# A change to a kernel

A Trainium2 kernel in Tile for eight cores. Each change is traced through the code before it is run; then its result is given, and at the end why.

## The inputs

From the reference program:

~~~python
kernel_name = 'mk_hybrid_d1_jaxref_r8_0e3858'
~~~

The reference program's inputs, by name, type and shape, before any split over the cores:

~~~text
L0_attn_a_hidden_states: bfloat16 [4, 1024, 128]
L0_attn_a_Wq: bfloat16 [128, 128]
L0_attn_a_bq: bfloat16 [128]
L0_attn_a_Wk: bfloat16 [128, 128]
L0_attn_a_bk: bfloat16 [128]
L0_attn_a_Wv: bfloat16 [128, 128]
L0_attn_a_bv: bfloat16 [128]
L0_attn_a_Wo: bfloat16 [128, 128]
L0_attn_a_bo: bfloat16 [128]
L0_attn_b_Wq: bfloat16 [128, 128]
L0_attn_b_bq: bfloat16 [128]
L0_attn_b_Wk: bfloat16 [128, 128]
L0_attn_b_bk: bfloat16 [128]
L0_attn_b_Wv: bfloat16 [128, 128]
L0_attn_b_bv: bfloat16 [128]
L0_attn_b_Wo: bfloat16 [128, 128]
L0_attn_b_bo: bfloat16 [128]
L0_ffn_gate_w: bfloat16 [32, 128]
L0_ffn_gate_bias: bfloat16 [32]
L0_ffn_expert_gate: bfloat16 [32, 64, 128]
L0_ffn_expert_up: bfloat16 [32, 64, 128]
L0_ffn_expert_down: bfloat16 [32, 128, 64]
L0_ffn_shared_gate: bfloat16 [128, 128]
L0_ffn_shared_up: bfloat16 [128, 128]
L0_ffn_shared_down: bfloat16 [128, 128]
~~~

## The kernel

This version passes the check below. Parts that the changes do not touch are left out, as marked.

~~~python
from contextlib import ExitStack
import numpy as np
import ml_dtypes
import concourse.bass as bass
import concourse.tile as tile
from concourse import mybir
from concourse.libnrt import (
    PhysicalAddress,
    get_dma_mask_from_physical,
    logical_to_physical_core_id,
)
from concourse.kernels.custom_comms.operand import DstId, remote_transfer
F32 = mybir.dt.float32
F32R = mybir.dt.float32r
BF16 = mybir.dt.bfloat16
F16 = mybir.dt.float16
I32 = mybir.dt.int32
ACT = mybir.ActivationFunctionType
ALU = mybir.AluOpType
AX = mybir.AxisListType
NC = 8
S, E = 1024, 128
OWN = 512
LH, RH = 25, 9
NK = LH + OWN + RH
QB = 86
NB = 6
SCALE = 8.0 ** -0.5
NEG = -1e30
SAFE = 60.0
def input_shard_spec():
    return {"L0_attn_a_hidden_states": (("core_a", "core_b"), None, None)}
def _block(b):
    nq = min(QB, OWN - QB * b)
    return nq, nq + LH + RH
# ... lines 36 to 48 left out
def _window_table():
    i = (np.arange(2)[:, None, None] * OWN + np.arange(OWN)[None, :, None])
    j = i - LH + np.arange(LH + RH + 1)[None, None, :]
    cs = i // 10 * 10
    ok = ((j >= cs) & (j < np.minimum(cs + 10, S))) | ((j >= i - 25) & (j < cs))
    ok &= (j >= 0) & (j < S)
    return np.where(ok, 0.0, NEG).reshape(2, 8, 64 * (LH + RH + 1)).astype(ml_dtypes.bfloat16)
def _const_f32():
    c = np.zeros((128, 148), np.float32)
    c[:, :128] = np.eye(128)
    for j in range(4):
        c[:, 128 + j] = (np.arange(128) // 8) % 4 == j
    c[:, 132:] = np.arange(128)[:, None] // 8 == np.arange(16)
    return c
def _selector():
    m = np.zeros((32, 16, 128), np.float16)
    for pr in range(16):
        m[2 * pr, pr, 0:64] = 1
        m[2 * pr + 1, pr, 64:128] = 1
    return m.reshape(32, 16 * 128)
def kernel(tc, ins, outs):
    nc = tc.nc
    out = outs[0]
    g = lambda k: ins["L0_" + k]
    V, A, P, T = nc.vector, nc.scalar, nc.gpsimd, nc.tensor
# ... lines 74 to 80 left out
    with (
        nc.allow_low_precision(reason="fp16/bf16 operands with fp32 accumulation"),
        nc.allow_non_contiguous_dma(reason="small bias loads"),
        tc.tile_pool(name="const", bufs=1) as cp,
        tc.tile_pool(name="work", bufs=2) as wp,
        tc.tile_pool(name="big", bufs=1) as bp,
        tc.tile_pool(name="rot3", bufs=3) as rp,
        tc.tile_pool(name="epool", bufs=5) as ep,
        tc.tile_pool(name="dram", bufs=2, space=bass.MemoryType.DRAM) as dp,
        tc.tile_pool(name="ps_s", bufs=3, space=bass.MemoryType.PSUM) as pss,
        tc.tile_pool(name="ps_m", bufs=1, space=bass.MemoryType.PSUM) as psm,
        tc.tile_pool(name="ps_a", bufs=1, space=bass.MemoryType.PSUM) as psa,
        ExitStack() as ctx,
    ):
        xs = bp.tile([128, OWN], F16, name="xs")
        xr = bp.tile([128, OWN], F16, name="xr")
        gas = [bp.tile([128, 8, 2, E], BF16, name=f"ga{hx}") for hx in range(2)]
        ctx.enter_context(tc.manual_schedule())
        xo = cp.tile([128, 4, E], BF16, name="xo")
        nc.sync.dma_start(
            out=xo[:].rearrange("p (h t) e -> p h (t e)", h=2),
            in_=x_in[0, bass.ds(hf * OWN, OWN), :].rearrange("(h p t) e -> p h (t e)", h=2, t=2))
        xh = cp.tile([LH + RH, E], BF16, name="xh")
        cf = cp.tile([128, 148], F32, name="cf")
        nc.scalar.dma_start(out=cf[:], in_=cf_d[:, :])
        nc.scalar.dma_start(out=xh[:], in_=x_in[0, OWN - LH:OWN + RH, :])
        ident = cf[:, 0:128]
        hms = cf[:, 128:132]
        nhalf = cp.tile([128, 8], F32, name="nhalf")
        V.memset(nhalf[:], -0.5)
        idb = cp.tile([128, 128], BF16, name="idb")
        hblk = cp.tile([128, 16], BF16, name="hblk")
        ones = cp.tile([16, 128], F32, name="ones")
        V.memset(ones[:], 1.0)
        consts = cp.tile([128, 2], F32, name="consts")
# ... lines 116 to 121 left out
        def load_w(eng, k):
            w = cp.tile([g(k).shape[0], 128], BF16, name=k + "_n")
            eng.dma_start(out=w[:], in_=g(k)[:, :])
            wn[k] = w
# ... lines 126 to 128 left out
        mk = cp.tile([QB, NB, 128], BF16, name="mk")
# ... lines 130 to 132 left out
        bcol_b = cp.tile([128, 4], BF16, name="bcol_b")
        bcols = ("attn_a_bq", "attn_a_bv", "attn_b_bq", "attn_b_bk")
        nc.sync.dma_start(out=bcol_b[:, 0:1], in_=g(bcols[0])[:].unsqueeze(1))
        brow = cp.tile([128, 3, 128], BF16, name="brow")
        brows = ("attn_a_bo", "attn_b_bo", "attn_b_bv")
        dperm = dp.tile([16, 128, 2, 64], BF16, name="dperm")
# ... lines 139 to 141 left out
        egT = cp.tile([128, 16, 128], BF16, name="egT")
        nc.sync.dma_start_transpose(
            egT[:].rearrange("p e i -> p (e i)"), g("ffn_expert_gate").rearrange("e i h -> (e i) h"))
        euT = cp.tile([128, 16, 128], BF16, name="euT")
        nc.sync.dma_start_transpose(
            euT[:].rearrange("p e i -> p (e i)"), g("ffn_expert_up").rearrange("e i h -> (e i) h"))
        edT = cp.tile([128, 16, 128], BF16, name="edT")
        nc.sync.dma_start_transpose(
            edT[:].rearrange("p e h -> p (e h)"), dperm[:].rearrange("e h s i -> (e h) (s i)"))
        gb_b = cp.tile([128, 32], BF16, name="gb_b")
        sel = cp.tile([32, 16, 128], F16, name="sel_w")
        def late_loads():
            load_w(nc.gpsimd, small[3])
            nc.gpsimd.dma_start(out=bcol_b[:, 1:2], in_=g(bcols[1])[:].unsqueeze(1))
            nc.gpsimd.dma_start(out=brow[:, 0], in_=g(brows[0])[:].unsqueeze(0).to_broadcast([128, 128]))
            for k in small[4:]:
                load_w(nc.gpsimd, k)
            for i, k in list(enumerate(brows))[1:]:
                nc.gpsimd.dma_start(out=brow[:, i], in_=g(k)[:].unsqueeze(0).to_broadcast([128, 128]))
            nc.gpsimd.dma_start(out=gb_b[:], in_=g("ffn_gate_bias")[:].unsqueeze(0).to_broadcast([128, 32]))
            nc.gpsimd.dma_start(out=sel[:].rearrange("e p k -> e (p k)"), in_=sel_d[:, :])
            for i in range(2, 4):
                nc.gpsimd.dma_start(out=bcol_b[:, i:i + 1], in_=g(bcols[i])[:].unsqueeze(1))
        def transpose_w(keys, dts):
            ps = psm.tile([128, 512], F32, name="m")
            pb = ps[:].bitcast(BF16)
            for i, k in enumerate(keys):
                n = g(k).shape[0]
                T.transpose(pb[:, 128 * i:128 * i + n], wn[k][:], idb[:n, :n])
            for i, (k, dt) in enumerate(zip(keys, dts)):
                n = g(k).shape[0]
                w = cp.tile([128, n], dt, name=k)
                V.tensor_copy(w[:], pb[:, 128 * i:128 * i + n])
                wT[k] = w
        def ln_stats(src, n, t):
            st = wp.tile([128, 4, 6], F32, name="ln_st")
            mv = wp.tile([128, 4, 2], F32, name="ln_mv", bufs=4)
            for i in range(t):
                V.bn_stats(st[:n, i], src[:n, i])
            for i in range(t):
                V.bn_aggr(mv[:n, i], st[:n, i])
            rr = wp.tile([128, 4], F32, name="ln_rr", bufs=4)
            P.tensor_scalar(rr[:n, :t], mv[:n, :t, 1], 1e-5, 1.0, ALU.add, ALU.mult)
            P.tensor_tensor(rr[:n, :t], rr[:n, :t], nhalf[:n, :t], ALU.pow)
            return mv, rr
        def ln_apply(dst, src, n, t, mvrr):
            mv, rr = mvrr
            for i in range(t):
                V.tensor_scalar(dst[:n, i], src[:n, i], mv[:n, i, 0:1], rr[:n, i:i + 1],
                                ALU.subtract, ALU.mult)
        def safe_heads(sq_q, sq_k, bank):
            nq, n = len(sq_q), len(sq_q) + len(sq_k)
            ps = bank()
            for i, sq in enumerate((*sq_q, *sq_k)):
                T.matmul(ps[:, 16 * i:16 * i + 16], lhsT=sq, rhs=hblk[:], start=True, stop=True, skip_group_check=True)
            mx = wp.tile([128, 2, 16], F32, name="sh_mx")
            for i, (lo, hi) in enumerate(((0, nq), (nq, n))):
                V.tensor_reduce(mx[:, i], ps[:, 16 * lo:16 * hi].rearrange("p (t h) -> p h t", h=16),
                                axis=AX.X, op=ALU.max)
            yield
            ps = bank()
            for i in range(2):
                T.transpose(ps[0:16, 128 * i:128 * i + 128], mx[:, i], ident)
            m2 = wp.tile([16, 2], F32, name="sh_m2")
            V.tensor_reduce(m2[:], ps[0:16, 0:256].rearrange("h (a t) -> h a t", a=2), axis=AX.X, op=ALU.max)
            ok = wp.tile([16, 1], F32, name="sh_ok")
            V.tensor_scalar(ok[:], m2[:, 0:1], m2[:, 1:2], SAFE * SAFE, ALU.mult, ALU.is_le)
            yield
            ps = bank()
            T.matmul(ps[:, 0:1], lhsT=ones[:], rhs=ok[:], start=True, stop=True)
            bad = wp.tile([128, 1], I32, name="sh_bad")
            V.tensor_scalar(bad[:], ps[:, 0:1], 15.5, None, ALU.is_lt)
            yield bad
        def when(bad):
            v = P.value_load(bad[0:1, 0:1], min_val=0, max_val=1)
            for arm in tc.Switch({mybir.EngineType.Pool: v}, 2):
                if arm == 1:
                    yield
        def gexp(x):
            P.tensor_tensor(x, consts[:, 0:1].unsqueeze(2).to_broadcast(list(x.shape)), x, ALU.pow)
        def ginv(x):
            P.tensor_tensor(x, x, consts[:, 1:2].to_broadcast(list(x.shape)), ALU.pow)
# ... lines 224 to 236 left out
        def strided(a, *dims):
            return bass.AP(a.tensor, a.offset, [a.ap[0], *dims])
        def small_ps():
            return psm.tile([128, 512], F32, name="m")
        def slot_ps():
            return pss.tile([128, 2, 512], F32, name="s")[:, 0]
        def moe_pre(xin, hx, bank=small_ps):
            src = xin[:, 2 * hx:2 * hx + 2]
            st = ln_stats(src, 128, 2)
            yield
            xl = wp.tile([128, 2, E], F32, name="xl_m")
            ln_apply(xl, src, 128, 2, st)
            ps = bank()
            for t in range(2):
                T.transpose(ps[:, 128 * t:128 * t + 128], xl[:, t], ident)
            xT32 = wp.tile([128, 2, 256], F32, name="xT32")[:, 0]
            V.tensor_copy(xT32, ps[:, 0:256])
            xT16 = wp.tile([128, 256], F16, name="xT16")
            A.copy(xT16[:], ps[:, 0:256])
            yield xT16
            pl = bank()
            for t in range(2):
                T.matmul(pl[:, 32 * t:32 * t + 32], lhsT=xT32[:, 128 * t:128 * t + 128], rhs=gw[:],
                         start=True, stop=True, skip_group_check=True)
            th = wp.tile([128, 2, 32], F32, name="th")
            A.activation(th[:].rearrange("p t e -> p (t e)"), pl[:, 0:64], ACT.Tanh, scale=0.5)
            yield
            ch = wp.tile([128, 2, 32], F32, name="ch")
            V.scalar_tensor_tensor(out=ch[:], in0=th[:], scalar=0.5,
                                   in1=gbh[:].unsqueeze(1).to_broadcast([128, 2, 32]), op0=ALU.mult, op1=ALU.add)
            sco = wp.tile([128, 2, 32], F32, name="sco")
            P.tensor_scalar(sco[:], th[:], 0.5, 0.5, ALU.mult, ALU.add)
            mx = wp.tile([128, 2, 4, 8], F32, name="mx")
# ... lines 270 to 272 left out
            gs = wp.tile([128, 2, 8], F32, name="gs")
            V.memset(gs[:], -3e38)
            yield
            V.tensor_tensor(gs[:, :, 0:4].unsqueeze(3), mx[:, :, :, 0:1], mx[:, :, :, 1:2], ALU.add)
            gm = wp.tile([128, 2, 8], F32, name="gm")
            for t in range(2):
                V.max(gm[:, t], gs[:, t])
            gsel = wp.tile([128, 2, 4], F32, name="gsel")
            V.tensor_tensor(gsel[:], gs[:, :, 0:4], gm[:, :, 1:2].to_broadcast([128, 2, 4]), ALU.is_ge)
            mkd = wp.tile([128, 2, 32], F32, name="mkd")
# ... lines 283 to 286 left out
            m8 = wp.tile([128, 2, 8], F32, name="m8")
            rep = wp.tile([128, 2, 32], F32, name="rep")
# ... lines 289 to 292 left out
            wk = wp.tile([128, 2, 32], F32, name="wk")
            sm = wp.tile([128, 2], F32, name="sm")
# ... lines 295 to 299 left out
            for t in range(2):
                V.tensor_scalar(wk[:, t], wk[:, t], sm[:, t:t + 1], None, ALU.mult)
            yield
            pw = bank()
            for t in range(2):
                T.transpose(pw[0:32, 128 * t:128 * t + 128], wk[:, t], ident)
            wTs = wp.tile([32, 256], F16, name="wTs")
            V.tensor_copy(wTs[:], pw[0:32, 0:256])
            yield src, xT16, wTs
        def last(gen):
            for r in gen:
                pass
            return r
        def moe_hidden():
            hw = hw_tile()
            return hw[:, 0:17], hw[:, 17:33]
        def hw_tile():
            return wp.tile([128, 33, 256], F16, name="HW")
        def w_dma(wTs, wB):
            wd = dp.tile([32, 256], F16, name="wd")
            nc.sync.dma_start(out=wd[:], in_=wTs[:])
            for s in range(2):
                nc.sync.dma_start(
                    out=wB[64 * s:64 * s + 64],
                    in_=wd[:].rearrange("(e s) t -> s e t", s=2)[s].unsqueeze(0).to_broadcast([64, 16, 256]))
        def w_pe(wTs, wB, k):
            sc = pss.tile([128, 2, 512], F32, name="s")
            for i in range(4):
                T.matmul(sc[:, i // 2, 256 * (i % 2):256 * (i % 2) + 256], lhsT=sel[:, 4 * k + i], rhs=wTs[:],
                         start=True, stop=True, skip_group_check=True)
            A.copy(wB[:, 4 * k:4 * k + 4].rearrange("p a b -> p (a b)"), sc[:].rearrange("p a b -> p (a b)"))
        def slot_mm(xT16, pp, evac):
            sc = pss.tile([128, 2, 512], F32, name="s")
            n = 2 if pp < 8 else 1
            for kk, (we, ws) in enumerate(((egT, sgT), (euT, suT))):
                for i in range(n):
                    lhsT = we[:, 2 * pp + i] if pp < 8 else ws[:]
                    T.matmul(sc[:, kk, 256 * i:256 * i + 256], lhsT=lhsT, rhs=xT16[:],
                             start=True, stop=True, skip_group_check=True)
            a = wp.tile([128, 512], F16, name="silu", bufs=6)
            A.activation(a[:, 0:256 * n], sc[:, 0, 0:256 * n], ACT.Silu)
            up = sc[:, 1, 0:256 * n]
            if evac:
                ub = wp.tile([128, 512], F16, name="up", bufs=6)
                A.copy(ub[:, 0:256 * n], up)
                up = ub[:, 0:256 * n]
            return a[:, 0:256 * n], up
        def slot_hu(H, pp, au):
            hp = H[:, 2 * pp:2 * pp + au[0].shape[1] // 256].rearrange("p a b -> p (a b)")
            V.tensor_tensor(hp, *au, ALU.mult)
        def moe_mul(eng, H, wB, pp):
            hp = H[:, 2 * pp:2 * pp + 2].rearrange("p a b -> p (a b)")
            eng.tensor_tensor(hp, hp, wB[:, 2 * pp:2 * pp + 2].rearrange("p a b -> p (a b)"), ALU.mult)
        def moe_down(H, acc, prs):
            for pr in prs:
                for t in range(2):
                    T.matmul(acc[:, 128 * t:128 * t + 128], lhsT=H[:, pr, 128 * t:128 * t + 128],
                             rhs=(edT[:, pr] if pr < 16 else sdT[:]),
                             start=(pr == 16 and t == 0), stop=(pr == 15), skip_group_check=True)
        def moe_out(dst, acc, src):
            V.tensor_tensor(dst[:].rearrange("p t e -> p (t e)"), acc[:, 0:256],
                            src.rearrange("p t e -> p (t e)"), ALU.add)
        def step(gen, n=1):
            for _ in range(n):
                r = next(gen, None)
            return r
        xlh = bp.tile([128, 1, E], F32, name="xl_h")
        xl = bp.tile([128, 4, E], F32, name="xl_a")
        st = ln_stats(xo, 128, 4)
        sth = ln_stats(xh[:].unsqueeze(1), LH + RH, 1)
        late_loads()
        V.tensor_copy(idb[:], ident)
        V.tensor_copy(hblk[:], cf[:, 132:148])
        bcol = cp.tile([128, 4], F32, name="bcol")
        bqs = cp.tile([128, 1], F32, name="bqs")
        gbh = cp.tile([128, 32], F32, name="gbh")
        V.tensor_copy(bcol[:, 0:1], bcol_b[:, 0:1])
        transpose_w(small[0:3], [F32] * 3)
        ln_apply(xl, xo, 128, 4, st)
        ln_apply(xlh, xh[:].unsqueeze(1), LH + RH, 1, sth)
        xT = bp.tile([128, NK], F32, name="xT_a")
        pt = pss.tile([128, 2, 512], F32, name="s")
        for t in range(4):
            T.transpose(pt[:, 0, 128 * t:128 * t + 128], xl[:, t], ident)
        T.transpose(pt[:, 1, 0:LH + RH], xlh[:LH + RH, 0], ident[:LH + RH, :LH + RH])
        V.tensor_copy(xT[:, LH:LH + OWN].rearrange("f (h p t) -> f h t p", h=2, t=2),
                      pt[:, 0].rearrange("f (h t p) -> f h t p", h=2, t=2))
        A.copy(xT[:, 0:LH], pt[:, 1, 0:LH])
        A.copy(xT[:, LH + OWN:], pt[:, 1, LH:LH + RH])
        kT = bp.tile([128, NK], F32, name="kT_a")
        pk = pss.tile([128, 2, 512], F32, name="s")
        T.matmul(pk[:, 0], lhsT=wT["attn_a_Wk"][:], rhs=xT[:, 0:512], start=True, stop=True)
        T.matmul(pk[:, 1, 0:NK - 512], lhsT=wT["attn_a_Wk"][:], rhs=xT[:, 512:], start=True, stop=True)
        A.copy(kT[:, 0:512], pk[:, 0])
        A.copy(kT[:, 512:], pk[:, 1, 0:NK - 512])
        sqk = wp.tile([128, NK], BF16, name="sq_b", bufs=3)
        A.activation(sqk[:], kT[:], ACT.Square)
        qm = bp.tile([128, 4, OWN], F32, name="qm_a")
        pq = pss.tile([128, 2, 512], F32, name="s")
        T.matmul(pq[:, 0], lhsT=wT["attn_a_Wq"][:], rhs=xT[:, LH:LH + OWN], start=True, stop=True)
        q32 = bp.tile([128, 4, E], F32, name="x3")[:].rearrange("p t e -> p (t e)")
        V.tensor_scalar(q32, pq[:, 0], bcol[:, 0:1], SCALE, ALU.add, ALU.mult)
        for j in range(4):
            V.tensor_scalar(qm[:, j], q32, hms[:, j:j + 1], None, ALU.mult)
        sqq = wp.tile([128, NK], BF16, name="sq_b", bufs=3)
        A.activation(sqq[:, 0:OWN], q32, ACT.Square)
        vb = bp.tile([128, NB, 16, 10], F32R, name="vb_a")
        on = cp.tile([128, NB, 16, 2], F32, name="ones_a")
        vp = bp.tile([128, 8, 4, 160], F16, name="vp")
# ... lines 409 to 411 left out
        pv = pss.tile([128, 2, 512], F32, name="s")
        for b in range(NB):
            nq, nk = _block(b)
            T.matmul(pv[:nk, b // 4, 128 * (b % 4):128 * (b % 4) + 128], lhsT=xT[:, QB * b:QB * b + nk],
                     rhs=wT["attn_a_Wv"][:], start=True, stop=True, skip_group_check=True)
        for b0, b1, i in ((0, 4, 0), (4, 5, 1), (5, 6, 1)):
            nk = _block(b0)[1]
            c0 = 128 * (b0 % 4)
            V.tensor_copy(vb[:nk, b0:b1, :, 0:8].rearrange("p b h d -> p (b h) d"),
                          pv[:nk, i, c0:c0 + 128 * (b1 - b0)].rearrange("p (h d) -> p h d", d=8))
        oT = bp.tile([128, OWN], F32, name="oT_a")
        pes, os_ = {}, {}
        def a_qk(b):
            nq, nk = _block(b)
            q0 = QB * b
            pes[b] = wp.tile([128, 4, 4 * QB], F32R, name="pe")
            sc = [pss.tile([128, 2, 512], F32, name="s") for _ in range(2)]
            for j in range(4):
                for gg in range(4):
                    T.matmul(sc[gg // 2][:nk, gg % 2, j * nq:(j + 1) * nq],
                             lhsT=kT[32 * gg:32 * gg + 32, q0:q0 + nk],
                             rhs=qm[32 * gg:32 * gg + 32, j, q0:q0 + nq],
                             start=(j == 0), stop=False, skip_group_check=True)
            for gg in range(4):
                T.matmul(sc[gg // 2][:nk, gg % 2, 0:4 * nq], lhsT=mk[:nq, b, 0:nk],
                         rhs=idb[:nq, 0:nq].unsqueeze(1).to_broadcast([nq, 4, nq]),
                         start=False, stop=True, skip_group_check=True)
            for gp in range(2):
                A.activation(pes[b][:nk, 2 * gp:2 * gp + 2, 0:4 * nq], sc[gp][:nk, :, 0:4 * nq], ACT.Exp)
        def a_pv(b, acc=None):
            nq, nk = _block(b)
            if acc is None:
                acc = psa.tile([128, 512], F32, name="a")
            for h in range(16):
                hw = min(16, h + 8)
                T.matmul(acc[:nq, h * 10:hw * 10],
                         lhsT=pes[b][:nk, h // 4, (h % 4) * nq:(h % 4 + 1) * nq],
                         rhs=vb[:nk, b, h:hw, :].rearrange("p h d -> p (h d)"),
                         start=True, stop=True, skip_group_check=True)
            av = acc[:nq, 0:160].rearrange("p (h d) -> p h d", d=10)
            rc = wp.tile([128, 16, 1], F32, name="rc")
            V.reciprocal(rc[:nq], av[:, :, 8:9])
            os_[b] = wp.tile([128, 16, 8], F32, name="o_a")
            V.tensor_tensor(os_[b][:nq], av[:, :, 0:8], rc[:nq].to_broadcast([nq, 16, 8]), ALU.mult)
        def a_tr(b):
            nq, nk = _block(b)
            pt = psm.tile([128, 512], F32, name="m")
            T.transpose(pt[:, 0:nq], os_[b][:nq].rearrange("p h d -> p (h d)"), ident[:nq, :nq])
            V.tensor_scalar(oT[:, QB * b:QB * b + nq], pt[:, 0:nq], bcol[:, 1:2], None, ALU.add)
        def a_exact(bad):
            NW, CK = LH + RH + 1, 64 + LH + RH
            for _ in when(bad):
                qd = dp.tile([128, OWN], F32, name="ax_qd", bufs=1)
                kd = dp.tile([128, NK], F32, name="ax_kd", bufs=1)
                vd = dp.tile([NK, 128], F32, name="ax_vd", bufs=1)
                od = dp.tile([128, OWN], F32, name="ax_od", bufs=1)
# ... lines 468 to 483 left out
                for h in range(16):
# ... lines 485 to 488 left out
                    P.dma_start(out=ka[p].rearrange("c (d j) -> c d j", d=8),
                                in_=bass.AP(kh.tensor, kh.offset, [(64, 8), (NK, 8), (1, CK)]))
                    vh = vd[:, p]
                    P.dma_start(out=va[p].rearrange("c (j d) -> c j d", d=8),
                                in_=bass.AP(vh.tensor, vh.offset, [(64 * 128, 8), (128, CK), (1, 8)]))
                    P.dma_start(out=mw[p, 0:64 * NW], in_=win_d[bass.ds(hf, 1)].rearrange("o c f -> (o c) f"))
                for i0 in (0, 32):
                    def qw(d):
                        return qa[:, 64 * d + i0:64 * d + i0 + 32].unsqueeze(2).to_broadcast([128, 32, NW])
                    def kw(d):
                        return strided(ka[:, CK * d + i0:], (1, 32), (1, NW))
                    P.tensor_tensor(sc, qw(0), kw(0), ALU.mult)
                    for d in range(1, 8):
                        P.tensor_tensor(tm, qw(d), kw(d), ALU.mult)
                        P.tensor_tensor(sc, sc, tm, ALU.add)
                    P.tensor_tensor(sc, sc, mw[:, i0 * NW:(i0 + 32) * NW].rearrange("p (i w) -> p i w", w=NW), ALU.add)
                    P.tensor_copy(tm, sc)
                    fold(tm, NW, tmp=(t1, t2))
# ... lines 507 to 514 left out
                    for d in range(8):
                        P.tensor_tensor(tm, sc, strided(va[:, 8 * i0 + d:], (8, 32), (8, NW)), ALU.mult)
                        fold(tm, NW)
                        P.tensor_copy(oa[:, d, i0:i0 + 32].unsqueeze(2), tm[:, :, 0:1])
                for h in range(16):
                    p = slice(8 * h, 8 * h + 8)
                    P.dma_start(out=od[p].rearrange("d (c i) -> c d i", c=8), in_=oa[p])
                P.dma_start(out=oX[:], in_=od[:])
                P.tensor_tensor(oX[:], oX[:], bcol[:, 1:2].to_broadcast([128, OWN]), ALU.add)
        x1 = bp.tile([128, 4, E], F32, name="x1")
        oX = bp.tile([128, OWN], F32, name="x2")
        P.memset(oX[:], 0.0)
        def a_wo(hx):
            c = slice(256 * hx, 256 * hx + 256)
            V.copy_predicated(oT[:, c], bad[:].to_broadcast([128, 256]), oX[:, c])
            ps = psm.tile([128, 512], F32, name="m")
            for t in range(2):
                lhsT = oT[:].rearrange("f (h p t) -> f h t p", h=2, t=2)[:, hx, t]
                T.matmul(ps[:, 128 * t:128 * t + 128], lhsT=lhsT, rhs=wT["attn_a_Wo"][:],
                         start=True, stop=True, skip_group_check=True)
            V.tensor_tensor(x1[:, 2 * hx:2 * hx + 2].rearrange("p t e -> p (t e)"), ps[:, 0:256],
                            xb[:, 2 * hx:2 * hx + 2].rearrange("p t e -> p (t e)"), ALU.add)
        a_qk(0)
        transpose_w(small[3:4], [F32])
        a_qk(1)
        sh = safe_heads([sqq[:, 128 * i:128 * i + 128] for i in range(4)],
                        [sqk[:, c:c + 128] for c in (0, 128, 256, 384, NK - 128)], small_ps)
        step(sh)
        a_pv(0)
        step(sh)
        xb = bp.tile([128, 4, E], F32, name="xb")
        P.tensor_tensor(xb[:], xo[:], brow[:, 0:1].to_broadcast([128, 4, 128]), ALU.add)
        for b in range(2, NB):
# ... lines 548 to 553 left out
            if b == 5:
                xT0 = step(p0)
            a_pv(b - 1)
            if b == 3:
                transpose_w(small[4:], [F32] + [BF16] * 6 + [F32])
                sgT, suT, sdT, gw = (wT["ffn_" + k] for k in ("shared_gate", "shared_up", "shared_down", "gate_w"))
            if b == 2:
                bad = step(sh)
                a_exact(bad)
            if b == 4:
                a_wo(0)
                p0 = moe_pre(x1, 0)
                step(p0)
        a_pv(NB - 1, slot_ps())
        a_tr(NB - 2)
        step(p0)
        m0 = {8: slot_mm(xT0, 8, True)}
        a_tr(NB - 1)
        a_wo(1)
        step(p0)
        m0[0] = slot_mm(xT0, 0, True)
        cc = ctx.enter_context(tc.collective(
            replica_groups=[list(range(NC))], sems=3, shared_outs=[xr[:], gas[0][:], gas[1][:]]))
        x2 = bp.tile([128, 4, E], F32, name="x2")
        x2b = bp.tile([128, 4, E], F32, name="x2b")
        qb = bp.tile([128, 4, OWN], F16, name="qm_b")
        kb = bp.tile([128, 2, OWN], F16, name="kT_b")
        qs16 = bp.tile([128, OWN], F16, name="qs_b")
        def b_v(si, t0, n, ps):
            V.tensor_tensor(
                vp[:, 4 * si + t0:4 * si + t0 + n].rearrange("p t g (j c) -> p t (g j) c", c=40)[:, :, :, 0:8],
                ps.rearrange("p (t h d) -> p t h d", t=n, d=8),
                brow[:, 2].rearrange("p (h d) -> p h d", d=8).unsqueeze(1).to_broadcast([128, n, 16, 8]), ALU.add)
        def b_own(hx):
            c = slice(256 * hx, 256 * hx + 256)
            P.tensor_tensor(x2b[:, 2 * hx:2 * hx + 2], x2[:, 2 * hx:2 * hx + 2],
                            brow[:, 1:2].to_broadcast([128, 2, 128]), ALU.add)
            st = ln_stats(x2[:, 2 * hx:2 * hx + 2], 128, 2)
            yield
            xl = wp.tile([128, 2, E], F32, name="xl_m")
            ln_apply(xl, x2[:, 2 * hx:2 * hx + 2], 128, 2, st)
            ps = psm.tile([128, 512], F32, name="m")
            for t in range(2):
                T.transpose(ps[:, 128 * t:128 * t + 128], xl[:, t], ident)
            V.tensor_copy(xs[:, c], ps[:, 0:256])
            yield
            ps = pss.tile([128, 2, 512], F32, name="s")
            T.matmul(ps[:, 0, 0:256], lhsT=wT["attn_b_Wq"][:], rhs=xs[:, c], start=True, stop=True, skip_group_check=True)
            T.matmul(ps[:, 1, 0:256], lhsT=wT["attn_b_Wk"][:], rhs=xs[:, c], start=True, stop=True, skip_group_check=True)
            for t in range(2):
                T.matmul(ps[:, 0, 256 + 128 * t:384 + 128 * t], lhsT=xs[:, c][:, 128 * t:128 * t + 128],
                         rhs=wT["attn_b_Wv"][:], start=True, stop=True, skip_group_check=True)
            q16 = qs16[:, c]
            A.activation(q16, ps[:, 0, 0:256], ACT.Identity, bias=bqs[:], scale=SCALE)
            A.activation(kb[:, 0, c], ps[:, 1, 0:256], ACT.Identity, bias=bcol[:, 3:4])
            for j in range(4):
                V.tensor_scalar(qb[:, j, c], q16, hms[:, j:j + 1], None, ALU.mult)
            b_v(0, 2 * hx, 2, ps[:, 0, 256:512])
            yield
        def moe_first(p0, p1, xT0, m0):
            h0, h1 = moe_hidden(), moe_hidden()
            m1 = {}
            def a0(*pps):
                for pp in pps:
                    m0[pp] = slot_mm(xT0, pp, pp in (0, 1, 2, 3, 4, 5))
            def b0(*pps):
                for pp in pps:
                    slot_hu(h0[0], pp, m0[pp])
            step(p1)
            a0(1)
            step(p0)
            xT1 = step(p1)
            b0(8, 0)
            a0(2)
            step(p1)
            w_dma(step(p0)[2], h0[1])
            b0(1)
            a0(3, 4)
            step(p1)
            a0(5)
            step(p1)
            b0(2, 3)
            wTs1 = step(p1)[2]
            a0(6)
            b0(4, 5)
            a0(7)
            b0(6)
            m1[8] = slot_mm(xT1, 8, False)
            b0(7)
            for i in range(8):
                m1[i] = slot_mm(xT1, i, False)
                slot_hu(h1[0], (8, *range(8))[i], m1[(8, *range(8))[i]])
                moe_mul(P if i % 2 == 0 else V, *h0, i)
                if i in (1, 2, 3, 4):
                    w_pe(wTs1, h1[1], i - 1)
                if i >= 4:
                    moe_mul(P if i in (5, 6) else V, *h1, i - 4)
            slot_hu(h1[0], 7, m1[7])
            for i in range(4, 8):
                moe_mul(P if i == 4 else V, *h1, i)
            return h0, h1
        def moe_end(h, src, dst):
            acc = psa.tile([128, 512], F32, name="a")
            moe_down(h[0], acc, (16, *range(16)))
            moe_out(dst, acc, src)
        h0, h1 = moe_first(p0, moe_pre(x1, 1), xT0, m0)
        moe_end(h0, x1[:, 0:2], x2[:, 0:2])
        o0, o1 = b_own(0), b_own(1)
        step(o0)
        moe_end(h1, x1[:, 2:4], x2[:, 2:4])
        step(o1)
        step(o0, 2)
        def send():
            for arm in tc.SwitchCoreId([mybir.EngineType.Pool], n=256):
                dst = logical_to_physical_core_id(arm.logical ^ 1, arm.node_id_4, trn_type="TRN2")
                pa = PhysicalAddress.from_phys(dst)
                mask = get_dma_mask_from_physical(arm.pa.phys, dst)
                cc.remote_dma_fused([remote_transfer(
                    dst_ids=[DstId(rid=pa.rid, pnc=pa.pnc)], dma_engine_mask=mask,
                    remote_sem=cc.sems[0].sem, src=xs[:], dst=xr[:])])
                cc.wait_inc(cc.sems[0], bin(mask).count("1"), acquire=[xr[:]])
        def kv_partner():
            ps = pss.tile([128, 2, 512], F32, name="s")
            T.matmul(ps[:, 0], lhsT=wT["attn_b_Wk"][:], rhs=xr[:], start=True, stop=True)
            for t in range(4):
                T.matmul(ps[:, 1, 128 * t:128 * t + 128], lhsT=xr[:, 128 * t:128 * t + 128],
                         rhs=wT["attn_b_Wv"][:], start=True, stop=True, skip_group_check=True)
            A.activation(kb[:, 1], ps[:, 0], ACT.Identity, bias=bcol[:, 3:4])
            b_v(1, 0, 4, ps[:, 1])
        units = [(qh, kt) for qh in range(2) for kt in range(8)]
        NU = len(units)
        es, ss, dns, pns, oaccs = {}, {}, {}, {}, {}
        x3 = bp.tile([128, 4, E], F32, name="x3")
        def b_scores(qh, kt, p):
            si, t = kt // 4, kt % 4
            sc = [pss.tile([128, 2, 512], F32, name="s") for _ in range(2)]
            for jx in range(2):
                for gg in range(4):
                    T.matmul(sc[gg // 2][:, gg % 2, 256 * jx:256 * jx + 256],
                             lhsT=kb[32 * gg:32 * gg + 32, si, 128 * t:128 * t + 128],
                             rhs=qb[32 * gg:32 * gg + 32, 2 * p + jx, 256 * qh:256 * qh + 256],
                             start=True, stop=True, skip_group_check=True)
            return sc
        def b_pv(acc, pn, kt):
            for j in range(4):
                for gg in range(4):
                    T.matmul(acc[32 * gg:32 * gg + 32, 0:256],
                             lhsT=vp[:, kt, gg, 32 * j:32 * j + 32], rhs=pn[:, j // 2, gg // 2, gg % 2, j % 2],
                             start=(kt == 0 and j == 0), stop=(kt == 7 and j == 3), skip_group_check=True)
        def b_exact(bad):
            for _ in when(bad):
                qd = dp.tile([128, OWN], F16, name="bx_qd", bufs=1)
                kd = dp.tile([32, 128, 32], F16, name="bx_kd", bufs=1)
                vd = dp.tile([S, 128], F16, name="bx_vd", bufs=1)
                od = dp.tile([128, OWN], F32, name="bx_od", bufs=1)
                P.dma_start(out=qd[:], in_=qs16[:])
                for si in range(2):
                    P.dma_start(out=kd[16 * si:16 * si + 16].rearrange("c f j -> f c j"),
                                in_=kb[:, si].rearrange("f (c j) -> f c j", j=32))
                for t in range(8):
                    P.dma_start(out=vd[128 * t:128 * t + 128].rearrange("k (h d) -> k h d", d=8),
                                in_=vp[:, t].rearrange("k g (j c) -> k (g j) c", c=40)[:, :, 0:8])
                qt = wp.tile([128, 4, 128], F16, name="silu", bufs=6)
                o = bp.tile([128, 4, E], F32, name="xb")
                P.memset(o[:], 0.0)
                for f in range(0, 128, 16):
                    for t in range(4):
                        P.dma_start(out=qt[:, t, f:f + 16],
                                    in_=qd[f:f + 16, 128 * t:128 * t + 128].rearrange("f q -> q f"))
                pa, pb = (hw_tile()[:].rearrange("p a b -> p (a b)") for _ in range(2))
                pr, kc, vc = pa[:, 0:8192].bitcast(F32), pb[:, 0:4096], pb[:, 4096:8192]
                sc = wp.tile([128, 4, 4 * QB], F32R, name="pe")[:].rearrange("p a b -> p (a b)").bitcast(F32)[:, 0:1024]
# ... lines 726 to 733 left out
                for c in range(32):
# ... lines 735 to 738 left out
                    for t0 in (0, 2):
                        for t in range(2):
                            P.tensor_tensor(p_fj, kc.rearrange("p (f j) -> p f j", j=32),
                                            qt[:, t0 + t].unsqueeze(2).to_broadcast([128, 128, 32]), ALU.mult)
                            p_d = p_fj.rearrange("p (h d) j -> p h j d", d=8)
                            fold(p_d, 8)
# ... lines 745 to 769 left out
        def qk(m):
            qh, kt = units[m // 2]
            p = m % 2
            if p == 0:
                es[m // 2] = ep.tile([128, 2, 2, 2, 2, 256], BF16, name="e")
            sc = b_scores(qh, kt, p)
            for gp in range(2):
                A.activation(es[m // 2][:, p, gp].rearrange("p i j q -> p i (j q)"), sc[gp][:], ACT.Exp)
        def den(m):
            n, p = m // 2, m % 2
            if p == 0:
                dns[n] = psm.tile([128, 512], F32, name="m")
# ... lines 782 to 785 left out
            if p == 1:
                rcp = rp.tile([128, 256], BF16, name="rcp")
                dsb = rp.tile([128, 256], F32, name="dsb")
                V.tensor_copy(dsb[:], dns[n][:, 0:256])
                V.reciprocal(rcp[:], dsb[:])
                pns[n] = es[n][:].bitcast(F16)
                for u in range(4):
                    dst = pns[n][:, u // 2, u % 2].rearrange("p i j q -> p (i j) q")
                    src = es[n][:, u // 2, u % 2].rearrange("p i j q -> p (i j) q")
                    share = {} if n == SWITCH_UNIT else {2: ((V, 0, 2), (P, 2, 4)), 3: ((P, 0, 4),)}
                    for eng, lo, hi in share.get(u, ((V, 0, 4),)):
                        eng.tensor_tensor(dst[:, lo:hi], src[:, lo:hi],
                                          rcp[:].unsqueeze(1).to_broadcast([128, hi - lo, 256]), ALU.mult)
        def pv(n):
            qh, kt = units[n]
            if kt == 0:
                oaccs[qh] = psa.tile([128, 512], F32, name="a")
            b_pv(oaccs[qh], pns[n], kt)
            if kt == 7:
                obs[qh] = wp.tile([128, 256], F32, name="ob")
                V.tensor_copy(obs[qh][:], oaccs[qh][:, 0:256])
        obs = {}
        def pick(qh):
            V.copy_predicated(obs[qh][:], bad[:].to_broadcast([128, 256]), obX[:, 256 * qh:256 * qh + 256])
        def wo(qh):
            ps = slot_ps()
            for t in range(2):
                T.matmul(ps[:, 128 * t:128 * t + 128], lhsT=obs[qh][:, 128 * t:128 * t + 128],
                         rhs=wT["attn_b_Wo"][:], start=True, stop=True, skip_group_check=True)
            V.tensor_tensor(x3[:, 2 * qh:2 * qh + 2].rearrange("p t e -> p (t e)"), ps[:, 0:256],
                            x2b[:, 2 * qh:2 * qh + 2].rearrange("p t e -> p (t e)"), ALU.add)
        SWITCH_UNIT = 10
        sqs = []
        def square(eng, src):
            sq = wp.tile([128, NK], BF16, name="sq_b", bufs=3)
            if eng is A:
                A.activation(sq[:, 0:OWN], src, ACT.Square)
            else:
                eng.tensor_tensor(sq[:, 0:OWN], src, src, ALU.mult)
            sqs.append([sq[:, 128 * i:128 * i + 128] for i in range(4)])
        obX = bp.tile([128, OWN], F32, name="oT_a")
        qk(0)
        step(o1)
        for m in range(2 * NU):
            if m == 0:
                step(o1)
                send()
                square(P, qs16[:])
                square(P, kb[:, 0])
            if m == 7:
                kv_partner()
            if m + 1 < 2 * NU:
                qk(m + 1)
            if m % 2 == 0 and m >= 6:
# ... lines 840 to 843 left out
            if m == 8:
                square(A, kb[:, 1])
            if m == 13:
                sh = safe_heads(sqs[0], sqs[1] + sqs[2], slot_ps)
            if m in (13, 15, 17):
                bad = step(sh)
            if m == 2 * SWITCH_UNIT + 1:
                b_exact(bad)
            if m == 23:
                pick(0)
            if m == 25:
                wo(0)
                p0 = moe_pre(x3, 0, slot_ps)
            if m == 27:
                step(p0)
            if m == 29:
                xT0 = step(p0)
        pv(NU - 3)
        pv(NU - 2)
        step(p0)
        pv(NU - 1)
        step(p0)
        m0 = {8: slot_mm(xT0, 8, True)}
        pick(1)
        wo(1)
        m0[0] = slot_mm(xT0, 0, True)
        ov = out.rearrange("b (c h p t) e -> p (b c) h (t e)", c=2, h=2, t=2)
        ys = [bp.tile([128, 2, E], BF16, name=f"y{hx}") for hx in range(2)]
        def gather(hx):
            return cc.remote_dma_broadcast_einops(gas[hx][:], ys[hx][:], remote_sem=cc.sems[1 + hx],
                                                  repeat="R p t e -> S p R t e")
        def store(hx, inc):
            cc.wait_inc(cc.sems[1 + hx], inc, acquire=[gas[hx][:]])
            nc.sync.dma_start(out=ov[:, :, hx], in_=gas[hx][:].rearrange("p r t e -> p r (t e)"))
        h0, h1 = moe_first(p0, moe_pre(x3, 1, slot_ps), xT0, m0)
        moe_end(h0, x3[:, 0:2], ys[0])
        i0 = gather(0)
        moe_end(h1, x3[:, 2:4], ys[1])
        i1 = gather(1)
        store(0, i0)
        store(1, i1)
~~~

## The check

Each version is built for the chip and then run in the instruction-level simulator with its race detector on. The run must end, and the outputs must be finite and agree with the reference within bounds. A version can fail by a data race, a semaphore race, a deadlock, NaN or inf, wrong values, a read of memory that it has not written, or a refusal by the build. The simulator fills memory that was never written with NaN and refuses most reads of bytes that still belong to an earlier tile. Tile gives a tile its slot at its first write; tiles of one tag take their slots in the order in which the code first writes them, while other ready work may be reordered; a deadlock over slots is found when the kernel is built.

## Change 1, to the kernel above

~~~diff
--- before.py
+++ after.py
@@ -336,11 +336,11 @@
                     lhsT = we[:, 2 * pp + i] if pp < 8 else ws[:]
                     T.matmul(sc[:, kk, 256 * i:256 * i + 256], lhsT=lhsT, rhs=xT16[:],
                              start=True, stop=True, skip_group_check=True)
-            a = wp.tile([128, 512], F16, name="silu", bufs=6)
+            a = wp.tile([128, 512], F16, name="silu", bufs=8)
             A.activation(a[:, 0:256 * n], sc[:, 0, 0:256 * n], ACT.Silu)
             up = sc[:, 1, 0:256 * n]
             if evac:
-                ub = wp.tile([128, 512], F16, name="up", bufs=6)
+                ub = wp.tile([128, 512], F16, name="up", bufs=8)
                 A.copy(ub[:, 0:256 * n], up)
                 up = ub[:, 0:256 * n]
             return a[:, 0:256 * n], up
@@ -570,14 +570,14 @@
         m0 = {8: slot_mm(xT0, 8, True)}
         a_tr(NB - 1)
         a_wo(1)
-        step(p0)
         m0[0] = slot_mm(xT0, 0, True)
         cc = ctx.enter_context(tc.collective(
             replica_groups=[list(range(NC))], sems=3, shared_outs=[xr[:], gas[0][:], gas[1][:]]))
         x2 = bp.tile([128, 4, E], F32, name="x2")
         x2b = bp.tile([128, 4, E], F32, name="x2b")
-        qb = bp.tile([128, 4, OWN], F16, name="qm_b")
-        kb = bp.tile([128, 2, OWN], F16, name="kT_b")
+        qb = bp.tile([128, 4, OWN], F32, name="qm_a")[:, 0:2].rearrange("p a b -> p (a b)").bitcast(F16)
+        qb = qb.rearrange("p (j t) -> p j t", j=4)
+        kb = bp.tile([128, NK], F32, name="kT_a")[:, 0:512].bitcast(F16).rearrange("p (s t) -> p s t", s=2)
         qs16 = bp.tile([128, OWN], F16, name="qs_b")
         def b_v(si, t0, n, ps):
             V.tensor_tensor(
@@ -586,9 +586,9 @@
                 brow[:, 2].rearrange("p (h d) -> p h d", d=8).unsqueeze(1).to_broadcast([128, n, 16, 8]), ALU.add)
         def b_own(hx):
             c = slice(256 * hx, 256 * hx + 256)
+            st = ln_stats(x2[:, 2 * hx:2 * hx + 2], 128, 2)
             P.tensor_tensor(x2b[:, 2 * hx:2 * hx + 2], x2[:, 2 * hx:2 * hx + 2],
                             brow[:, 1:2].to_broadcast([128, 2, 128]), ALU.add)
-            st = ln_stats(x2[:, 2 * hx:2 * hx + 2], 128, 2)
             yield
             xl = wp.tile([128, 2, E], F32, name="xl_m")
             ln_apply(xl, x2[:, 2 * hx:2 * hx + 2], 128, 2, st)
@@ -610,59 +610,67 @@
                 V.tensor_scalar(qb[:, j, c], q16, hms[:, j:j + 1], None, ALU.mult)
             b_v(0, 2 * hx, 2, ps[:, 0, 256:512])
             yield
-        def moe_first(p0, p1, xT0, m0):
+        def moe_both(p0, p1, xT0, m0, x, dst, after0):
             h0, h1 = moe_hidden(), moe_hidden()
             m1 = {}
             def a0(*pps):
                 for pp in pps:
-                    m0[pp] = slot_mm(xT0, pp, pp in (0, 1, 2, 3, 4, 5))
+                    if pp not in m0:
+                        m0[pp] = slot_mm(xT0, pp, True)
             def b0(*pps):
                 for pp in pps:
                     slot_hu(h0[0], pp, m0[pp])
             step(p1)
-            a0(1)
             step(p0)
+            a0(1, 2)
             xT1 = step(p1)
-            b0(8, 0)
-            a0(2)
+            a0(3)
+            step(p0)
             step(p1)
+            a0(4)
             w_dma(step(p0)[2], h0[1])
-            b0(1)
-            a0(3, 4)
+            b0(8)
             step(p1)
-            a0(5)
+            a0(5, 6)
+            b0(0, 1)
             step(p1)
-            b0(2, 3)
+            b0(2)
+            a0(7)
             wTs1 = step(p1)[2]
-            a0(6)
-            b0(4, 5)
-            a0(7)
-            b0(6)
+            b0(3, 4)
             m1[8] = slot_mm(xT1, 8, False)
-            b0(7)
+            b0(5, 6, 7)
+            acc = psa.tile([128, 512], F32, name="a")
             for i in range(8):
-                m1[i] = slot_mm(xT1, i, False)
+                m1[i] = slot_mm(xT1, i, i in (1, 3))
                 slot_hu(h1[0], (8, *range(8))[i], m1[(8, *range(8))[i]])
-                moe_mul(P if i % 2 == 0 else V, *h0, i)
                 if i in (1, 2, 3, 4):
                     w_pe(wTs1, h1[1], i - 1)
-                if i >= 4:
-                    moe_mul(P if i in (5, 6) else V, *h1, i - 4)
+                if i in (2, 3, 4, 5):
+                    moe_mul(P, *h0, 2 * i - 4)
+                    moe_mul(V, *h0, 2 * i - 3)
+                if i == 4:
+                    moe_down(h0[0], acc, (16, *range(8)))
+                if i >= 5:
+                    moe_mul(P if i > 5 else V, *h1, i - 5)
+                if i == 6:
+                    moe_down(h0[0], acc, range(8, 16))
+                    moe_out(dst[0], acc, x[:, 0:2])
+            step(after0)
             slot_hu(h1[0], 7, m1[7])
-            for i in range(4, 8):
-                moe_mul(P if i == 4 else V, *h1, i)
-            return h0, h1
-        def moe_end(h, src, dst):
+            for i in range(3, 5):
+                moe_mul(V, *h1, i)
             acc = psa.tile([128, 512], F32, name="a")
-            moe_down(h[0], acc, (16, *range(16)))
-            moe_out(dst, acc, src)
-        h0, h1 = moe_first(p0, moe_pre(x1, 1), xT0, m0)
-        moe_end(h0, x1[:, 0:2], x2[:, 0:2])
+            moe_down(h1[0], acc, (16, *range(8)))
+            step(after0)
+            for i in range(5, 8):
+                moe_mul(V, *h1, i)
+            moe_down(h1[0], acc, range(8, 16))
+            step(after0)
+            moe_out(dst[1], acc, x[:, 2:4])
         o0, o1 = b_own(0), b_own(1)
-        step(o0)
-        moe_end(h1, x1[:, 2:4], x2[:, 2:4])
-        step(o1)
-        step(o0, 2)
+        moe_both(p0, moe_pre(x1, 1), xT0, m0, x1, (x2[:, 0:2], x2[:, 2:4]), o0)
+        step(o1, 2)
         def send():
             for arm in tc.SwitchCoreId([mybir.EngineType.Pool], n=256):
                 dst = logical_to_physical_core_id(arm.logical ^ 1, arm.node_id_4, trn_type="TRN2")
@@ -713,7 +721,7 @@
                 for t in range(8):
                     P.dma_start(out=vd[128 * t:128 * t + 128].rearrange("k (h d) -> k h d", d=8),
                                 in_=vp[:, t].rearrange("k g (j c) -> k (g j) c", c=40)[:, :, 0:8])
-                qt = wp.tile([128, 4, 128], F16, name="silu", bufs=6)
+                qt = wp.tile([128, 4, 128], F16, name="silu", bufs=8)
                 o = bp.tile([128, 4, E], F32, name="xb")
                 P.memset(o[:], 0.0)
                 for f in range(0, 128, 16):
@@ -792,7 +800,8 @@
                 for u in range(4):
                     dst = pns[n][:, u // 2, u % 2].rearrange("p i j q -> p (i j) q")
                     src = es[n][:, u // 2, u % 2].rearrange("p i j q -> p (i j) q")
-                    share = {} if n == SWITCH_UNIT else {2: ((V, 0, 2), (P, 2, 4)), 3: ((P, 0, 4),)}
+                    share = {2: ((V, 0, 2), (P, 2, 4)), 3: ((P, 0, 4),)}
+                    share = {SWITCH_UNIT: {}, NU - 1: {3: ((V, 0, 2), (P, 2, 4))}}.get(n, share)
                     for eng, lo, hi in share.get(u, ((V, 0, 4),)):
                         eng.tensor_tensor(dst[:, lo:hi], src[:, lo:hi],
                                           rcp[:].unsqueeze(1).to_broadcast([128, hi - lo, 256]), ALU.mult)
@@ -825,7 +834,6 @@
             sqs.append([sq[:, 128 * i:128 * i + 128] for i in range(4)])
         obX = bp.tile([128, OWN], F32, name="oT_a")
         qk(0)
-        step(o1)
         for m in range(2 * NU):
             if m == 0:
                 step(o1)
@@ -859,14 +867,15 @@
             if m == 29:
                 xT0 = step(p0)
         pv(NU - 3)
+        m0 = {8: slot_mm(xT0, 8, True)}
+        step(p0)
+        m0[0] = slot_mm(xT0, 0, True)
         pv(NU - 2)
-        step(p0)
+        m0[1] = slot_mm(xT0, 1, True)
+        m0[2] = slot_mm(xT0, 2, True)
         pv(NU - 1)
-        step(p0)
-        m0 = {8: slot_mm(xT0, 8, True)}
         pick(1)
         wo(1)
-        m0[0] = slot_mm(xT0, 0, True)
         ov = out.rearrange("b (c h p t) e -> p (b c) h (t e)", c=2, h=2, t=2)
         ys = [bp.tile([128, 2, E], BF16, name=f"y{hx}") for hx in range(2)]
         def gather(hx):
@@ -875,10 +884,11 @@
         def store(hx, inc):
             cc.wait_inc(cc.sems[1 + hx], inc, acquire=[gas[hx][:]])
             nc.sync.dma_start(out=ov[:, :, hx], in_=gas[hx][:].rearrange("p r t e -> p r (t e)"))
-        h0, h1 = moe_first(p0, moe_pre(x3, 1, slot_ps), xT0, m0)
-        moe_end(h0, x3[:, 0:2], ys[0])
-        i0 = gather(0)
-        moe_end(h1, x3[:, 2:4], ys[1])
-        i1 = gather(1)
-        store(0, i0)
-        store(1, i1)
+        def after():
+            incs.append(gather(0))
+            yield
+        incs = []
+        moe_both(p0, moe_pre(x3, 1, slot_ps), xT0, m0, x3, ys, after())
+        incs.append(gather(1))
+        store(0, incs[0])
+        store(1, incs[1])
~~~

### Trace

1. The diff in order, contents only.
   - `slot_mm`: tags `silu` and `up` in `wp` go from 6 to 8 slots.
   - Before the collective, one `step(p0)` goes.
   - `qb` becomes a F16 view of a second `qm_a` tile, and `kb` a F16 view of a second `kT_a` tile (both `bp`, one slot).
   - `b_own`: `ln_stats` moves before the `x2b` add.
   - `moe_first`/`moe_end` become `moe_both`, which splits the down projections, adds evacuations for m1[1] and m1[3], and steps `after0`.
   - Calls: `o0` is stepped inside `moe_both`, then `step(o1, 2)`; the `step(o1)` after `qk(0)` goes.
   - `b_exact`: `silu` gets `bufs=8`.
   - `den`: the V/P share changes for unit 15.
   - Tail: m0[8], m0[0], m0[1], m0[2] are issued earlier; `gather(0)` sits in generator `after`.

2. Generator counts for `moe_pre`. The passing code consumes six yields (`step(p0)[2]` is the sixth), and six are printed: stats, `xT16`, `th`, `gs`, `wk`, final tuple. Layer 1 now takes three outside (b=4, b=5, after `a_pv`), then three in `moe_both`, the last being `step(p0)[2]`. Layer 2 takes m=27, m=29 and one after `pv(13)`, then the same three. For p1: `step`, `xT1 = step`, `step`, `step`, `step`, `wTs1 = step` makes six, with `xT16` second. Both tuples arrive where indexed.

3. `b_own` has three yields. o0 receives three `step(after0)`. o1 receives `step(o1, 2)` and the one at m=0. `qk(0)` precedes the last o1 step: unit (0,0) reads `kb[.., 0, 0:128]` and `qb[.., 0:256]`, both written by o0 stage 3 with c = 0:256. `qk(1)` runs after o1 is complete. `send()` reads `xs`, whose second half was written in o1 stage 2. No read runs ahead of its write.

4. Does o0 stage 1 read x2 too early? `moe_out(dst[0], acc, x[:, 0:2])` is emitted at i=6, and the first `step(after0)` follows the loop. x2[:,0:2] is written by then. In layer 2 the same slot emits `gather(0)` after ys[0] is written; the second and third steps return None through `next(gen, None)`. `incs` is assigned before the generator runs and holds two entries before either `store`.

5. Views. `qm_a`: [128,4,512] F32, `[:, 0:2]` gives 1024 words, 2048 F16, reshaped to [4,512]. `kT_a`: 512 of 546 words gives 1024 F16, reshaped to [2,512]. Shapes equal the old ones. Starts are multiples of four bytes, so alignment is fine. Operands are still F16 for both matmul sides.

6. Can the second `qm_a` or `kT_a` tile wait for ever? The printed readers of the first are `a_qk` up to b=5, the `sqk` square and the `hms` loop. All precede the first `qb` write in o0 stage 3, and none waits on it. Any `a_exact` reads come at b=2. The first `kb` write is ACT's in that stage, also later. The same reuse pattern is present for `x2`, `x3` and `oT_a`. Scratch tags in the unprinted parts of `a_exact` and `b_exact` cannot be read; a later tile of either tag inside `b_exact` would conflict with live `qb`/`kb`, and no printed line makes one.

7. Slots of `silu`. Allocation order in layer 1: m0[8],0,1,2,3,4 (six), then `b0(8)`, then 5,6 (eight). m0[7] is the ninth and takes m0[8]'s slot, freed by `b0(8)` earlier on V. m1[8] needs m0[0]'s, freed by `b0(0, 1)`; m1[0] needs m0[1]'s. For m1[1], m0[2]'s went at `b0(2)`. `up` gets nine m0 tiles; m1[1] is the tenth, over m0[0], and m1[3] over m0[1]. In layer 2 four m0 tiles exist on entry, and `if pp not in m0` skips 1 and 2. The count never passes eight live.

8. PSUM. `ps_s` takes 3 × 2 banks, `ps_m` and `ps_a` one each: eight. m1[8] stays in its slot until `slot_hu` at i=0. At i=1: m1[0] held, m1[1] evacuated by ACT, `w_pe` takes another. At i=3: m1[2] is held, w_pe(1) drains on ACT, m1[3] takes the third and is evacuated; V then frees m1[2]. At i=4: m1[4] held, `w_pe(3)` has a free slot. At i=7, m1[6] and m1[7] are held; V reads m1[6] in the loop and m1[7] after o0 stage 1, whose input x2 is finished. o0 stage 2 uses `m`, stage 3 a free `s` slot. Each waiting PE instruction depends only on work earlier in the text.

9. Split accumulation on h0. `moe_down(h0[0], acc, (16, *range(8)))` at i=4 needs H 16 (`b0(8)`) and products pp 0..3. The muls at i=2,3,4 cover pp 0..5. `range(8, 16)` at i=6 needs pp 4..7, finished at i=5. `start` is true only for pr=16, t=0. As the Trainium skill's PSUM page has it, that clears written bits over the whole bank and not the data, so t=1's first write overwrites and the later ones add. Between the halves other matmuls write other banks, so the bits survive.

10. h1. `slot_hu` at i writes pp 8,0,..,6, and 7 after the loop. Muls: i=5,6,7 do 0,1,2, then 3,4. The first down needs 0..3. Then 5,6,7 and the second down. Weights: `w_pe` k=0..3 write rows 4k..4k+4 by i=4, before the first mul. pp 7's product follows its `slot_hu`. Every product is formed once.

11. Is `ps_a` shared wrongly? The second acc is first written after `moe_out(dst[0])` has its reads recorded, and its PE writes wait for that release. V reaches that `moe_out` without needing the second acc. In layer 2 the previous holder is oaccs[1], copied in `pv(15)` before `moe_both`. Both handovers drain.

12. `h0[1]` is now first touched by `w_dma`, before `b0(8)`; `HW` has two slots, and its printed earlier holders are finished moe tiles or `b_exact`'s pair. `w_dma` writes columns 17..32 of the tile and `slot_hu` 0..16, so they are disjoint.

13. `den` for n=15: u=2 all V; u=3 V 0:2 and P 2:4, disjoint and in SBUF, which GpSimd may touch. For n=10, `{}` as before; others keep the old table.

14. Tail. slot_mm tiles are all evacuated, so the three `s` slots keep turning while PE interleaves `pv(14)` and `pv(15)`, which use `a`. xT0 exists from m=29. `wo(1)` writes x3[:,2:4] before p1's stats. The sems and gather order are unchanged.

15. Space: `silu` and `up` add 2 × 2 × 1 KiB per partition; `qm_b` (4 KiB) and `kT_b` (2 KiB) go. The net falls.

16. Weighing: no printed line yields a fault. The riskiest new access is `qb`/`kb` living in `qm_a`/`kT_a`. The `a_qk` loop ending before `moe_both` closes the printed part, and the unprinted scratch tags of `b_exact` remain the residual doubt. Forecast: the version should pass; failing that, a slot deadlock at build would be the likeliest.

Verdict before the run: it passes the check (chance of passing: 81 in 100).

### Result

The version passed the check.

## Why change 1 passed

A near version was refused by the build:

~~~text
ValueError: Not enough space for pool "epool" with 40 kb per partition, max_allocated=0 in MemoryType.SB. There was 36.65625 kb per partition left
Pool allocated at kernel.py:111
~~~

From that version to this one:

~~~diff
--- before.py
+++ after.py
@@ -576,6 +576,7 @@
         x2 = bp.tile([128, 4, E], F32, name="x2")
         x2b = bp.tile([128, 4, E], F32, name="x2b")
-        qb = bp.tile([128, 4, OWN], F16, name="qm_b")
-        kb = bp.tile([128, 2, OWN], F16, name="kT_b")
+        qb = bp.tile([128, 4, OWN], F32, name="qm_a")[:, 0:2].rearrange("p a b -> p (a b)").bitcast(F16)
+        qb = qb.rearrange("p (j t) -> p j t", j=4)
+        kb = bp.tile([128, NK], F32, name="kT_a")[:, 0:512].bitcast(F16).rearrange("p (s t) -> p s t", s=2)
         qs16 = bp.tile([128, OWN], F16, name="qs_b")
         def b_v(si, t0, n, ps):
~~~

The place most likely to break is SBUF space. Raising `silu` and `up` from `bufs=6` to `bufs=8` adds 2 tags × 2 slots × 1,024 B, or 4 KiB per partition. The near version differs only in keeping the tags `qm_b` (4 × 512 × 2 B = 4 KiB) and `kT_b` (2 × 512 × 2 B = 2 KiB). Its message says that `epool` needs 40 KiB and 36.65625 KiB were left, so it was 3.34375 KiB short. Making `qb` and `kb` views of new tiles under `qm_a` and `kT_a` returns 6 KiB. By that sum 42.65625 KiB are left and 2.65625 KiB are spare. Taking the 4 KiB of growth back out of the message's figure gives 40.65625 KiB, so the kernel before the change likely had only 0.65625 KiB spare.

The rule behind the sum: a tag reserves its `bufs` slots at the size of its largest tile, and `bp` is declared with `bufs=1`, so it has one slot per tag. `qb` fills 4 of the 8 KiB of `qm_a`, and `kb` fills 2,048 of the 2,184 B of `kT_a`.

The reuse is safe in the printed lines. The last readers of the old tiles are in `a_qk`, which ends before `b_own` first writes the views, and nothing later reads the old `qm` or `kT`. No chip run is shown.

The trace in hindsight. The forecast was right. One detail in step 6 is false: it lists the `hms` loop among the readers of the first tiles, but `V.tensor_scalar(qm[:, j], q32, ...)` writes `qm` and reads `q32`. Its conclusion stands, since that write also comes before the views are written. Step 15 decides the space question by the net: plus 4 KiB, minus 6 KiB, so 2 KiB less than a kernel that fits. It does not form the margin, and step 16 ranks the reuse above space, although the near version shows that without the reuse the build refuses. Steps 5 and 6 close the reuse by shapes and by the last readers in `a_qk`. Step 6 left open the unprinted scratch tags in `a_exact` and `b_exact`; the pass settles that they cause no build deadlock or refusal here. Step 2 rests on the printed yields of `moe_pre`, which is partly left out. The pass agrees with its count of six.

To carry over. When a change raises `bufs` in a nearly full SBUF, add up the bytes of every tag that grows or disappears. Where a tag is dropped for a view of an older one-slot tag, check that the view fits and that the old tile's last reader comes before the view's first write.
